# A change to a kernel

A Trainium2 kernel in raw Bass. Each change is traced through the code before it is run; then its result is given, and at the end why.

## The inputs

From the reference program:

~~~python
kernel_name = 'mk_vit_tower_cls_d2_tok_img768_r4_91ecee'
~~~

The reference program's inputs, by name, type and shape:

~~~text
x: float32 [32, 3, 64, 64]
cls_tok: float32 [1, 1, 192]
L0_tok_W: float32 [192, 768]
L0_attn_e: float32 [2, 512, 192]
L0_attn_p: float32 [2, 512, 192]
L0_attn_ln_w: float32 [192]
L0_attn_W_qk: float32 [12, 192]
L0_attn_W_o: float32 [192, 2304]
L0_attn_wte: float32 [50257, 192]
L0_ffn_attn_q: float32 [4, 192, 768]
L0_ffn_attn_k: float32 [4, 192, 768]
L0_ffn_attn_v: float32 [4, 192, 768]
L0_ffn_attn_o: float32 [4, 768, 192]
L0_ffn_ffn_wi: float32 [4, 192, 768]
L0_ffn_ffn_wo: float32 [4, 768, 192]
L0_ffn_ln1: float32 [4, 192]
L0_ffn_ln2: float32 [4, 192]
L0_ffn_ln_f: float32 [192]
L0_ffn_rel_emb: float32 [32, 12]
L0_ffn_gate_w: float32 [2, 192, 8]
L0_ffn_moe_w1: float32 [2, 8, 192, 768]
L0_ffn_moe_w2: float32 [2, 8, 768, 192]
L1_attn_A_real: float32 [64]
L1_attn_A_imag: float32 [64]
L1_attn_B: float32 [64, 192]
L1_attn_C: float32 [192, 64]
L1_ffn_wr: float32 [16, 192]
L1_ffn_w1: float32 [16, 768, 192]
L1_ffn_b1: float32 [16, 768]
L1_ffn_w2: float32 [16, 192, 768]
L1_ffn_b2: float32 [16, 192]
~~~

## The kernel

This version passes the check below. Parts that the changes do not touch are left out, as marked.

~~~python
from contextlib import ExitStack
import numpy as np
import concourse.bass as bass
from concourse import mybir
F32 = mybir.dt.float32
U32 = mybir.dt.uint32
ALU = mybir.AluOpType
ACT = mybir.ActivationFunctionType
AX = mybir.AxisListType
BATCH, SEQ, D = 32, 17, 192
TOK = BATCH * SEQ
IMGS = 7
TT = IMGS * SEQ
NT = 5
TPAD = NT * TT
LAST = TOK - (NT - 1) * TT
KD = D // 2
CH = TOK // 2
H = 12
DK = 64
HD = H * DK
FF = 768
FT = FF // 128
E0, E1 = 8, 16
LAYERS = 4
NPIX = 768
VOCAB = 50257
WROWS = 14
WCH = VOCAB // 128 // WROWS
WTAIL = VOCAB - WCH * WROWS * 128
WBUF = 4
W_PE = range(5, 8)
W_DVE = [j for j in range(WCH) if j not in W_PE]
NEG = -1.0e30
DT = 0.01
NSTATE = 64
def rows(g):
    return TT if g < NT - 1 else LAST
class Chain:
    def __init__(self, eng, sem):
        self.eng, self.sem, self.base, self.n = eng, sem, 0, 0
    def link(self, ins):
        self.n += 1
        ins.then_inc(self.sem, 1)
        self.eng.wait_ge(self.sem, self.base + self.n)
def build(nc, xst, w_tok, k2, cls, wte_main, wte_tail, ln_w, wqk, wot, causal, nreg, clsmask,
# ... lines 47 to 49 left out
    with ctx:
        def sb(name, shape, dt=F32):
            return ctx.enter_context(nc.sbuf_tensor(name, shape, dt))
        def sem(name):
            return ctx.enter_context(nc.semaphore(name))
        ps = ctx.enter_context(nc.psum_tensor("ps", [128, 8, 512], F32))
        res = sb("res", [TT, NT, D])
        hid = sb("hid", [TT, NT, D])
        xs = sb("xs", [TT, NT, D])
        xT = sb("xT", [KD, 2, TPAD])
        idn = sb("idn", [128, 128])
        mask_sb = sb("mask_sb", [TT, TT])
        biasM = sb("biasM", [TT, 12, TT])
        lnw_sb = sb("lnw_sb", [KD, 2, 1])
        ln1_sb = sb("ln1_sb", [KD, 2, LAYERS])
        ln2_sb = sb("ln2_sb", [KD, 2, LAYERS])
        lnc = [sb(f"lnc{i}", [KD, 2, 1]) for i in range(2)]
        idle = sb("idle", [TT, 1])
        stats = sb("stats", [TT, NT, 6])
        mv = sb("mv", [TT, NT, 2])
        rstd = sb("rstd", [TT, NT])
        mhalf = sb("mhalf", [TT, NT])
        prob = [sb(f"prob{i}", [TT, 12, TT]) for i in range(2)]
# ... lines 73 to 79 left out
        def w_part(i, *shape):
            n = shape[1] * shape[2]
            return wreg[0:shape[0], i:i + n].rearrange("p (a b) -> p a b", a=shape[1]), i + n
# ... lines 83 to 148 left out
        s_wot = sem("wot_in")
        wte_used = sem("wte_summed_dve")
        wte_used_pe = sem("wte_summed_pe")
        pe_sum_out = sem("pe_sum_out")
        zeroed = sem("zeroed")
        xp_ready = sem("xp_ready")
        fold_ready = sem("fold_ready")
        fold_out = sem("fold_out")
        tok_ready = sem("tok_ready")
        tok_out = sem("tok_out")
        n_stats = sem("norm_stats")
        n_rstd = sem("norm_rstd")
        n_scaled = sem("norm_scaled")
        n_T = sem("norm_transposed")
        n_outA = sem("norm_out_act")
        n_outD = sem("norm_out_dve")
        qs_ready = sem("qs_ready")
        a_s = sem("a_scores")
        a_masked = sem("a_masked")
        a_exp = sem("a_exp")
# ... lines 169 to 176 left out
        r_out = sem("rel_out")
# ... lines 178 to 204 left out
        o_out = sem("o_out")
# ... lines 206 to 208 left out
        y_out = sem("y_out")
# ... lines 210 to 223 left out
        p_chain = sem("pool_chain")
        fin = sem("fin")
        s_out = sem("out_stored")
        N_CONST = 15
        SCALE = 1.0 / float(np.sqrt(np.float32(D)))
        NORM_L = 3
        NORM_F = NORM_L + 2 * LAYERS
        def pos(h):
            return 6 * (h % 2) + h // 2
        block = ctx.enter_context(nc.Block())
        @block.sync
        def _(sp):
            sp.dma_start(wtok_sb[:, :, :], w_tok).then_inc(s_in, 16)
# ... lines 237 to 245 left out
            for dst, src in small:
                sp.dma_start(dst, src).then_inc(s_const, 16)
            for j in range(WCH):
                if j == 2:
                    sp.dma_start(wot_sb, wot).then_inc(s_wot, 16)
                if j >= WBUF:
                    if j - WBUF in W_PE:
# ... lines 253 to 256 left out
                if j == 6:
                    for dst, src in ((lnf_sb[:, :], ln_f.to_broadcast([TT, D])),
                                     (wr_sb[:, :, :], wr), (b2_sb[:, :], b2), (bt_sb[:, :, :], bt),
                                     (ct_sb[:, :], ct)):
                        sp.dma_start(dst, src).then_inc(s_cn2, 16)
            sp.wait_ge(zeroed, 2)
            sp.dma_start(part[0:WTAIL, len(W_DVE), :], wte_tail).then_inc(s_wtail, 16)
            sp.wait_ge(rbc_ready, 1)
            for L in range(LAYERS):
                lp, odd = divmod(L, 2)
                def load(dst, src, arrived, used, count):
                    if L:
                        sp.wait_ge(used, count)
                    sp.dma_start(dst, src[L]).then_inc(arrived, 16)
                load(wq_sb[:, :, :], wq, w_in["wq"], qk_ready, 12 * L)
                load(wk_sb[:, :, :], wk, w_in["wk"], qk_ready, 12 * L)
# ... lines 273 to 277 left out
                if odd:
# ... lines 279 to 281 left out
                    with sp.Fori(0, E0 // 2) as ep:
                        for u in range(2):
                            e = E0 * lp + 2 * ep + u
                            sp.wait_ge(up_ready[u], FT * (5 * lp + 1 + ep))
                            sp.dma_start(ew1_sb[u], ew1[bass.ds(e, 1)].rearrange("a p k f -> (a p) k f")).then_inc(e1_in[u], 16)
                            sp.wait_ge(down_ready[u], NT * (5 * lp + 1 + ep))
                            sp.dma_start(ew2_sb[u], ew2[bass.ds(e, 1)].rearrange("a p k f -> (a p) k f")).then_inc(e2_in[u], 16)
            with sp.Fori(0, E1 // 2) as ep:
                for u in range(2):
                    e = 2 * E0 + 2 * ep + u
                    sp.wait_ge(up_ready[u], FT * (5 * LAYERS // 2 + ep))
                    sp.dma_start(ew1_sb[u], ew1[bass.ds(e, 1)].rearrange("a p k f -> (a p) k f")).then_inc(e1_in[u], 16)
                    sp.wait_ge(down_ready[u], NT * (5 * LAYERS // 2 + ep))
                    sp.dma_start(eb1_sb[u][:, :], eb1[bass.ds(2 * ep + u, 1)].rearrange("a p f -> (a p) f")).then_inc(eb_in[u], 16)
                    sp.dma_start(ew2_sb[u], ew2[bass.ds(e, 1)].rearrange("a p k f -> (a p) k f")).then_inc(e2_in[u], 16)
            sp.wait_ge(fin, 1)
            for g in range(NT):
# ... lines 299 to 301 left out
        def _(pool):
            link = Chain(pool, p_chain)
            def norm_rstd(n):
                pool.wait_ge(n_stats, n + 1)
                nc.gpsimd.tensor_tensor(rstd[:, :], rstd[:, :], mhalf[:, :], ALU.pow).then_inc(n_rstd, 1)
            nc.gpsimd.memset(xp[:, :, :], 0.0).then_inc(zeroed, 1)
            nc.gpsimd.memset(part[:, len(W_DVE), :], 0.0).then_inc(zeroed, 1)
            nc.gpsimd.memset(mhalf[:, :], -0.5).then_inc(zeroed, 1)
            nc.gpsimd.memset(onesv[:, :], 1.0 / VOCAB).then_inc(zeroed, 1)
            nc.gpsimd.memset(ones[:, :], 1.0).then_inc(zeroed, 1)
            pool.wait_ge(s_in, 48)
            pool.wait_ge(zeroed, 5)
            for m in range(6):
                nc.gpsimd.tensor_copy(
# ... lines 316 to 318 left out
            norm_rstd(1)
            pool.wait_ge(s_const, 16 * N_CONST)
            pool.wait_ge(xp_ready, 6)
            for g in range(NT):
                if g == 0:
                    pool.wait_ge(n_outA, NT)
                    pool.wait_ge(n_outD, NT)
                if g == 1:
                    pool.wait_ge(r_ready, 1)
                if g >= 2:
                    pool.wait_ge(a_s, g - 1)
                for k in range(2):
                    nc.gpsimd.tensor_tensor(
                        qs[g % 2][:, k, :, :],
                        xT[:, k, g * TT:(g + 1) * TT].unsqueeze(1).to_broadcast([KD, H, TT]),
                        wqk_sb[:, k, :].unsqueeze(2).to_broadcast([KD, H, TT]), ALU.mult).then_inc(qs_ready, 1)
            pool.wait_ge(r_out, 1)
            for h in range(H):
                last = nc.gpsimd.tensor_tensor(
# ... lines 338 to 340 left out
                last.then_inc(biasm_ready, 1)
            pool.wait_ge(biasm_ready, H)
            pool.wait_ge(a_s, NT)
            for n, room in enumerate((kT[0][64:128, :, :], kT[1][0:64, :, :], qT[:, :, TOK:TPAD],
                                      kT[0][0:64, :, TOK:TPAD], kT[1][64:128, :, TOK:TPAD])):
                nc.gpsimd.memset(room, 0.0).then_inc(zero_kv, 1)
                pool.wait_ge(zero_kv, n + 1)
            norm_rstd(2)
            with pool.Fori(0, LAYERS) as L:
                norm_rstd(NORM_L + 2 * L)
                norm_rstd(NORM_L + 1 + 2 * L)
            for n in range(NORM_F, NORM_F + 3):
                norm_rstd(n)
        @block.scalar
        def _(act):
            def norm_out(v, col=None):
                for g in range(NT):
                    act.wait_ge(n_T, NT * v + g + 1)
                    src = ps[0:KD, 4 + g % 2, 0:TT]
                    dst = xT[:, 0, g * TT:(g + 1) * TT]
                    if col is None:
                        nc.scalar.activation(dst, src, ACT.Copy).then_inc(n_outA, 1)
                    else:
                        nc.scalar.activation(dst, src, ACT.Copy, scale=col[:, 0, :]).then_inc(n_outA, 1)
            def exps(i, scale):
                for h in range(H):
                    last = nc.scalar.activation(prob[i][:, pos(h), :], prob[i][:, pos(h), :], ACT.Exp,
                                                bias=nmx[i][:, h:h + 1], scale=scale,
                                                accum_out=rsum[i][:, h:h + 1])
                return last
            for f in range(6):
                act.wait_ge(fold_ready, f + 1)
                nc.scalar.activation(wfold[:, f, :], ps[:, f % 4, 0:D],
                                     ACT.Copy).then_inc(fold_out, 1)
            act.wait_ge(wte_used_pe, len(W_PE))
            nc.scalar.activation(pe_sum[:, :], ps[0:1, 0, 0:2 * D], ACT.Copy).then_inc(pe_sum_out, 1)
            act.wait_ge(s_const, 16 * N_CONST)
            norm_out(0, lnw_sb)
            for g in range(NT):
                act.wait_ge(a_masked, g + 1)
                exps(g % 2, SCALE).then_inc(a_exp, 1)
                for b in range(6):
                    act.wait_ge(a_p, 6 * g + b + 1)
                    nc.scalar.activation(po_sb[:, 2 * b:2 * b + 2, :].rearrange("p h d -> p (h d)"),
                                         ps[0:TT, 6 + b % 2, 0:2 * D], ACT.Copy).then_inc(a_pout, 1)
                for r in range(3):
                    act.wait_ge(a_T, 3 * g + r + 1)
                    nc.scalar.activation(probT[:, 4 * r:4 * r + 4, :].rearrange("p h t -> p (h t)"),
                                         ps[0:TT, 4 + r % 2, 0:4 * TT], ACT.Copy).then_inc(a_Tout, 1)
            act.wait_ge(avg_T, 1)
            nc.scalar.activation(avgB[:, :, :], ps[0:KD, 4, 0:2 * TT].rearrange("p (k t) -> p k t", k=2),
                                 ACT.Copy).then_inc(avg_out, 1)
            def hidden_out(j, u, func, bias=None):
                for f in range(FT):
                    act.wait_ge(up_ready[u], FT * j + f + 1)
                    b = 0.0 if bias is None else bias[:, f:f + 1]
                    nc.scalar.activation(hidden[u][:, f, :].rearrange("p (c n) -> p c n", c=2),
                                         ps[:, 2 * (f % 2):2 * (f % 2) + 2, 0:CH], func, bias=b).then_inc(hid_out, 1)
            act.wait_ge(zero_kv, 5)
            with act.Fori(0, LAYERS // 2) as lp:
                for odd in range(2):
                    L = 2 * lp + odd
                    norm_out(1 + 2 * L, lnc[0])
                    for m in range(6):
                        act.wait_ge(qk_ready, 12 * L + 2 * m + 1)
                        nc.scalar.activation(qT[:, m, 0:TOK].rearrange("p (c n) -> p c n", c=2),
                                             ps[:, 0:2, 0:CH], ACT.Copy).then_inc(q_out, 1)
                    for g in range(0, NT, 2):
                        act.wait_ge(v_ready, NT * L + g + 1)
                        nc.scalar.activation(v_sb[:, g, :].rearrange("p (c n) -> p c n", c=2),
                                             ps[0:TT, 4:6, 0:HD // 2], ACT.Copy).then_inc(v_outA, 1)
                    for g in range(-2, NT):
                        if g >= 0:
                            act.wait_ge(ctx_ready, NT * L + g + 1)
                            if g >= 1:
                                act.wait_ge(o_ready, NT * L + g)
                            nc.scalar.activation(
                                ctxT[:, :, :].rearrange("p m t -> p (m t)")[:, 0:4 * TT], ps[:, 6, 0:4 * TT],
                                ACT.Copy)
                            nc.scalar.activation(
                                ctxT[:, :, :].rearrange("p m t -> p (m t)")[:, 4 * TT:], ps[:, 7, 0:2 * TT],
                                ACT.Copy).then_inc(ctx_out, 1)
                        if g + 2 < NT:
                            act.wait_ge(s_max, NT * L + g + 3)
                            exps(g % 2, 1.0).then_inc(e_ready, 1)
                    norm_out(2 + 2 * L, lnc[1])
                    if odd:
                        act.wait_ge(g_mx, lp + 1)
                        nc.scalar.activation(gsm[:, 1, :], gsm[:, 0, :], ACT.Exp).then_inc(g_exp, 1)
                    hidden_out(5 * lp, odd, ACT.Relu)
                with act.Fori(0, E0 // 2) as ep:
                    for u in range(2):
                        hidden_out(5 * lp + 1 + ep, u, ACT.Gelu)
            norm_out(1 + 2 * LAYERS)
            norm_out(2 + 2 * LAYERS)
            act.wait_ge(g_mx, LAYERS // 2 + 1)
            for g in range(NT):
                nc.scalar.activation(cw[:, g, :], logit[:, g, :], ACT.Exp, bias=gsm[:, 0, g:g + 1],
                                     accum_out=gsm[:, 1, g:g + 1]).then_inc(g_exp, 1)
            act.wait_ge(cwT_ready, NT)
            nc.scalar.activation(cwT[:, 0:4 * TT], ps[0:E1, 2, 0:4 * TT], ACT.Copy).then_inc(cwT_out, 1)
            nc.scalar.activation(cwT[:, 4 * TT:], ps[0:E1, 3, 0:TT], ACT.Copy).then_inc(cwT_out, 1)
            with act.Fori(0, E1 // 2) as ep:
                for u in range(2):
                    act.wait_ge(eb_in[u], 16 * (ep + 1))
                    hidden_out(5 * LAYERS // 2 + ep, u, ACT.Gelu, eb1_sb[u])
        @block.vector
        def _(dve):
            chain = Chain(dve, d_chain)
            link = chain.link
            V = nc.vector
            def layer_norm(n, src, dst, eps, signal):
                for g in range(NT):
                    last = V.bn_stats(stats[:, g, :], src[:, g, :])
# ... lines 455 to 457 left out
                link(last)
                V.tensor_scalar(rstd[:, :], mv[:, :, 1], eps, None, ALU.add).then_inc(n_stats, 1)
                dve.wait_ge(n_rstd, n + 1)
                for g in range(NT):
                    ins = V.tensor_scalar(dst[:, g, :], src[:, g, :], mv[:, g, 0:1], rstd[:, g:g + 1],
                                          ALU.subtract, ALU.mult)
                    if signal:
                        ins.then_inc(n_scaled, 1)
                    elif g == NT - 1:
                        link(ins)
            def t5_norm(n, src, dst, signal):
                for g in range(NT):
                    last = V.tensor_tensor_reduce(out=dst[:, g, :], in0=src[:, g, :], in1=src[:, g, :], scale=1.0 / D,
                                                  scalar=0.0, op0=ALU.mult, op1=ALU.add, accum_out=mv[:, g, 1:2])
                link(last)
                V.tensor_scalar(rstd[:, :], mv[:, :, 1], 1e-6, None, ALU.add).then_inc(n_stats, 1)
                dve.wait_ge(n_rstd, n + 1)
                for g in range(NT):
                    ins = V.tensor_scalar(dst[:, g, :], src[:, g, :], rstd[:, g:g + 1], None, ALU.mult)
                    if signal:
                        ins.then_inc(n_scaled, 1)
                    elif g == NT - 1:
                        link(ins)
            def norm_out(v, col=None):
                for g in range(NT):
                    dve.wait_ge(n_T, NT * v + g + 1)
                    src = ps[0:KD, 6 + g % 2, 0:TT]
                    dst = xT[:, 1, g * TT:(g + 1) * TT]
                    if col is None:
                        V.tensor_copy(dst, src).then_inc(n_outD, 1)
                    else:
                        V.tensor_scalar(dst, src, col[:, 1, :], None, ALU.mult).then_inc(n_outD, 1)
            dve.wait_ge(s_const, 16 * N_CONST)
            c = lambda i: lam[:, i:i + 1]
# ... lines 492 to 510 left out
            def sum_wte(j):
                dve.wait_ge(s_wte[j % WBUF], 16 * (j // WBUF + 1))
                V.tensor_reduce(part[:, W_DVE.index(j), :], wte_sb[:, j % WBUF, :, :].rearrange("p r d -> p d r"),
                                AX.X, ALU.add).then_inc(wte_used, 1)
            for j in W_DVE[:5]:
                sum_wte(j)
            for g in range(NT):
                dve.wait_ge(tok_ready, g + 1)
                V.scalar_tensor_tensor(
                    out=res[:, g, :], in0=cls_sb[:, :], scalar=cmask_sb[:, 0:1],
                    in1=ps[0:TT, 4 + g % 4, 0:D], op0=ALU.mult, op1=ALU.add).then_inc(tok_out, 1)
            dve.wait_ge(tok_out, NT)
            layer_norm(0, res, xs, 1e-5, False)
            layer_norm(1, xs, xs, 1e-5, True)
            norm_out(0, lnw_sb)
            dve.wait_ge(r_ready, 1)
            V.tensor_copy(R_sb[:, :, :].rearrange("p t h -> p (t h)"), ps[0:TT, 7, 0:SEQ * H]).then_inc(r_out, 1)
            def masked_max0(g):
                i = g % 2
                dve.wait_ge(a_s, g + 1)
                if g >= 2:
                    dve.wait_ge(a_T, 3 * (g - 1))
                link(V.tensor_tensor(
                    prob[i][:, :, :].rearrange("p (c h) t -> p c h t", c=4),
                    ps[0:TT, 0:4, 0:3 * TT].rearrange("p c (h t) -> p c h t", h=3),
                    mask_sb[:, :].unsqueeze(1).unsqueeze(1).to_broadcast([TT, 4, 3, TT]), ALU.add))
                link(V.tensor_reduce(mx[i][:, :].rearrange("p (h c) -> p c h", c=2),
                                     prob[i][:, :, :].rearrange("p (c h) t -> p c h t", c=2), AX.X, ALU.max))
                V.tensor_scalar(nmx[i][:, :], mx[i][:, :], -SCALE, None, ALU.mult).then_inc(a_masked, 1)
            later = iter(W_DVE[5:])
            masked_max0(0)
            for g in range(NT):
                i = g % 2
                sum_wte(next(later))
                dve.wait_ge(a_exp, g + 1)
                link(V.reciprocal(rinv[:, :], rsum[i][:, :]))
                link(V.tensor_scalar(rinv[:, :], rinv[:, :], nreg_sb[:, 0:1], None, ALU.mult))
# ... lines 548 to 555 left out
                dve.wait_ge(a_y, g + 1)
                V.tensor_tensor(res[:, g, :], res[:, g, :], ps[0:TT, 5, 0:D], ALU.add).then_inc(a_yout, 1)
            for j in later:
                sum_wte(j)
            dve.wait_ge(wte_used, len(W_DVE))
            dve.wait_ge(s_wtail, 16)
            link(V.tensor_reduce(psum_all[:, :], part[:, :, :].rearrange("p j d -> p d j"), AX.X, ALU.add))
            dve.wait_ge(pe_sum_out, 1)
            link(V.tensor_tensor(psum_all[0:1, :], psum_all[0:1, :], pe_sum[:, 0:D], ALU.add))
            V.tensor_tensor(psum_all[0:1, :], psum_all[0:1, :], pe_sum[:, D:2 * D], ALU.add).then_inc(avg_sum, 1)
            dve.wait_ge(rbc_ready, 1)
            dve.wait_ge(a_yout, NT)
# ... lines 568 to 574 left out
            def gate_weights(v, width):
                for g in range(NT):
                    link(V.tensor_scalar(cwb[:, 0:width], iota_sb[:, 0:width], idf[:, g, 0:1], gsm[:, 2, g:g + 1],
                                         ALU.is_equal, ALU.mult))
                    link(V.tensor_scalar(cw[:, g, 0:width], iota_sb[:, 0:width], idf[:, g, 1:2], gsm[:, 3, g:g + 1],
                                         ALU.is_equal, ALU.mult))
                    ins = V.tensor_tensor(cw[:, g, 0:width], cw[:, g, 0:width], cwb[:, 0:width], ALU.add)
                    if g == NT - 1:
                        ins.then_inc(cw_ready, 1)
                        dve.wait_ge(cw_ready, v + 1)
                    else:
                        link(ins)
            def top2(src, width):
                V.memset(idle[:, :], 0.0)
                for g in range(NT):
                    last = V.max(top[:, g, :], src[:, g, 0:width])
                link(last)
                V.memset(idle[:, :], 0.0)
                for g in range(NT):
                    last = V.max_index(idx[:, g, :], top[:, g, :], src[:, g, 0:width])
                link(last)
                link(V.tensor_copy(idf[:, :, :], idx[:, :, 0:2]))
            def layer(lp, odd, base, per):
                L = 2 * lp + odd
                chain.base, chain.n = base, 0
                for w, src in enumerate((ln1_sb, ln2_sb)):
                    last = V.tensor_copy(lnc[w][:, :, :], src[:, :, bass.ds(L, 1)])
                link(last)
                t5_norm(NORM_L + 2 * L, hid, xs, True)
                norm_out(1 + 2 * L, lnc[0])
                for m in range(6):
                    dve.wait_ge(qk_ready, 12 * L + 2 * m + 2)
                    V.tensor_copy(kT[0][0:64, m, 0:TOK].rearrange("p (c n) -> p c n", c=2), ps[0:64, 2:4, 0:CH])
                    V.tensor_copy(kT[1][64:128, m, 0:TOK].rearrange("p (c n) -> p c n", c=2),
                                  ps[64:128, 2:4, 0:CH]).then_inc(k_out, 1)
                for g in range(1, NT, 2):
# ... lines 611 to 613 left out
                def masked_max(g):
                    i = g % 2
                    dve.wait_ge(s_ready, NT * L + g + 1)
                    ins = V.tensor_tensor(
                        prob[i][:, :, :].rearrange("p (c h) t -> p c (h t)", c=4), ps[0:TT, 0:4, 0:3 * TT],
                        biasM[:, :, :].rearrange("p (c h) t -> p c (h t)", c=4), ALU.add)
                    ins.then_inc(s_masked, 1)
                    dve.wait_ge(s_masked, NT * L + g + 1)
                    link(V.tensor_reduce(mx[i][:, :].rearrange("p (h c) -> p c h", c=2),
                                         prob[i][:, :, :].rearrange("p (c h) t -> p c h t", c=2), AX.X, ALU.max))
                    V.tensor_scalar(nmx[i][:, :], mx[i][:, :], -1.0, None, ALU.mult).then_inc(s_max, 1)
                def add_o(g):
                    dve.wait_ge(o_ready, NT * L + g + 1)
                    V.tensor_tensor(hid[:, g, :], hid[:, g, :], ps[0:TT, 7, 0:D], ALU.add).then_inc(o_out, 1)
                def normalise(g):
                    i = g % 2
                    dve.wait_ge(e_ready, NT * L + g + 1)
                    link(V.reciprocal(rinv[:, :], rsum[i][:, :]))
                    V.tensor_tensor(prob[i][:, :, :].rearrange("p (c h) t -> p c h t", c=2),
                                    prob[i][:, :, :].rearrange("p (c h) t -> p c h t", c=2),
                                    rinv[:, :].rearrange("p (h c) -> p c h", c=2).unsqueeze(3).to_broadcast([TT, 2, 6, TT]),
                                    ALU.mult).then_inc(p_ready, 1)
                masked_max(0)
                masked_max(1)
                normalise(0)
                for g in range(NT):
                    for r in range(3):
                        if r == 2 and g >= 1:
                            add_o(g - 1)
                        dve.wait_ge(at_ready, 3 * (NT * L + g) + r + 1)
                        V.tensor_copy(probT[:, 4 * r:4 * r + 4, :].rearrange("p h t -> p (h t)"),
                                      ps[0:TT, 4 + (15 * odd + 3 * g + r) % 2, 0:4 * TT]).then_inc(at_out, 1)
                    if g + 1 < NT:
                        normalise(g + 1)
                    if g + 2 < NT:
                        masked_max(g + 2)
                add_o(NT - 1)
                dve.wait_ge(o_out, NT * (L + 1))
                t5_norm(NORM_L + 1 + 2 * L, hid, xs, True)
                norm_out(2 + 2 * L, lnc[1])
                if odd:
                    dve.wait_ge(lg_ready, lp + 1)
                    V.tensor_copy(logit[:, :, 0:E0], ps[0:TT, 7, 0:NT * E0].rearrange(
                        "p (g e) -> p g e", g=NT)).then_inc(lg_out, 1)
                    dve.wait_ge(lg_out, lp + 1)
                    top2(logit, E0)
                    V.tensor_tensor(gsm[:, 0, :], top[:, :, 1], top[:, :, 0], ALU.subtract).then_inc(g_mx, 1)
                    dve.wait_ge(g_exp, lp + 1)
                    link(V.tensor_scalar(gsm[:, 4, :], gsm[:, 1, :], 1.0, None, ALU.add))
                    link(V.reciprocal(gsm[:, 2, :], gsm[:, 4, :]))
                    link(V.tensor_tensor(gsm[:, 3, :], gsm[:, 1, :], gsm[:, 2, :], ALU.mult))
                    gate_weights(lp, E0)
                add_ffn(10 * lp + odd, 5 * lp, odd)
                assert chain.n == per, (odd, chain.n)
            def add_ffn(t, j, u):
                for g in range(NT):
                    dve.wait_ge(down_ready[u], NT * j + g + 1)
                    r = rows(g)
                    V.tensor_tensor(hid[0:r, g, :], hid[0:r, g, :],
                                    ps[0:r, 4 + g % 4, 0:D], ALU.add).then_inc(y_out, 1)
                dve.wait_ge(y_out, NT * (t + 1))
                V.memset(idle[:, :], 0.0)
            def add_expert(t, j, u, e, dst):
                dve.wait_ge(y_out, NT * t)
                for g in range(NT):
                    dve.wait_ge(down_ready[u], NT * j + g + 1)
                    r = rows(g)
                    V.scalar_tensor_tensor(out=dst[0:r, g, :],
                                           in0=ps[0:r, 4 + g % 4, 0:D],
                                           scalar=cw[0:r, g, bass.ds(e, 1)], in1=dst[0:r, g, :],
                                           op0=ALU.mult, op1=ALU.add).then_inc(y_out, 1)
            base = chain.n
            PER = [2 + NT + NT + 1, 2 + NT + NT + 1 + 3 + 3 + 3 * NT - 1]
            with dve.Fori(0, LAYERS // 2) as lp:
                for odd in range(2):
                    layer(lp, odd, base + (PER[0] + PER[1]) * lp + PER[0] * odd, PER[odd])
                with dve.Fori(0, E0 // 2) as ep:
                    for u in range(2):
                        add_expert(10 * lp + 2 + 2 * ep + u, 5 * lp + 1 + ep, u, 2 * ep + u, hid)
            chain.base, chain.n = 0, base + (PER[0] + PER[1]) * (LAYERS // 2)
            dve.wait_ge(y_out, NT * 20)
            t5_norm(NORM_F, hid, xs, False)
            dve.wait_ge(s_cn2, 16 * 5)
# ... lines 697 to 718 left out
            for g in range(NT):
                dve.wait_ge(ss_y, g + 1)
                r = rows(g)
                V.tensor_tensor(res[0:r, g, :], res[0:r, g, :],
                                ps[0:r, 4 + g % 4, 0:D], ALU.add).then_inc(ss_yout, 1)
            dve.wait_ge(ss_yout, NT)
            layer_norm(NORM_F + 2, res, xs, 1e-5, True)
            norm_out(2 + 2 * LAYERS)
            dve.wait_ge(n_scaled, NT * (3 + 2 * LAYERS))
            for g in range(NT):
                last = V.tensor_tensor(res[:, g, :], res[:, g, :], xs[:, g, :], ALU.add)
            link(last)
            dve.wait_ge(lg_ready, LAYERS // 2 + 1)
            link(V.tensor_copy(logit[:, :, :], ps[0:TT, 0, 0:NT * E1].rearrange("p (g e) -> p g e", g=NT)))
            link(V.tensor_reduce(gsm[:, 5, :], logit[:, :, :], AX.X, ALU.max))
            V.tensor_scalar(gsm[:, 0, :], gsm[:, 5, :], -1.0, None, ALU.mult).then_inc(g_mx, 1)
            dve.wait_ge(g_exp, LAYERS // 2 + NT)
            link(V.reciprocal(gsm[:, 4, :], gsm[:, 1, :]))
            link(V.tensor_tensor(logit[:, :, :], cw[:, :, :],
# ... lines 738 to 743 left out
            for g in range(NT):
                dve.wait_ge(b2_ready, g + 1)
                r = rows(g)
                V.tensor_tensor(res[0:r, g, :], res[0:r, g, :], ps[0:r, 4 + g % 4, 0:D], ALU.add).then_inc(b2_out, 1)
            dve.wait_ge(b2_out, NT)
            with dve.Fori(0, E1 // 2) as ep:
                for u in range(2):
                    add_expert(20 + 2 * ep + u, 5 * LAYERS // 2 + ep, u, 2 * ep + u, res)
            dve.wait_ge(y_out, NT * 36)
            V.tensor_copy(lam[:, 14:15], lam[:, 13:14]).then_inc(fin, 1)
        @block.tensor
        def _(pe):
            T = nc.tensor
            def slot(g, n=TT):
                return ps[0:n, 4 + g % 4, 0:D]
            def tile(g, r=TT):
                return slice(g * TT, g * TT + r)
            def norm_transposes(v):
                for g in range(NT):
                    pe.wait_ge(n_scaled, NT * v + g + 1)
                    if g >= 2:
                        pe.wait_ge(n_outA, NT * v + g - 1)
                        pe.wait_ge(n_outD, NT * v + g - 1)
                    for k in range(2):
                        last = T.transpose(ps[0:KD, 4 + 2 * k + g % 2, 0:TT],
                                           xs[:, g, k * KD:(k + 1) * KD], idn[0:TT, 0:TT])
                    last.then_inc(n_T, 1)
            def normed(v):
                pe.wait_ge(n_outA, NT * (v + 1))
                pe.wait_ge(n_outD, NT * (v + 1))
            pe.wait_ge(s_in, 48)
# ... lines 775 to 793 left out
                for row in range(0, WROWS, 2):
                    last = T.matmul(ps[:, 0, 0:2 * D], ones[:, :],
                                    wte_sb[:, j % WBUF, row:row + 2, :].rearrange("p r d -> p (r d)"),
                                    start=(j == W_PE[0] and row == 0), stop=(j == W_PE[-1] and row == WROWS - 2))
                last.then_inc(wte_used_pe, 1)
            pe.wait_ge(s_const, 16 * N_CONST)
            norm_transposes(0)
            normed(0)
            for t in range(SEQ):
                last = T.matmul(ps[0:TT, 7, t * H:(t + 1) * H], oh_sb[:, t, :], rel_sb[:, :], start=True, stop=True)
            last.then_inc(r_ready, 1)
            def scores(g):
                pe.wait_ge(qs_ready, 2 * (g + 1))
                if g >= 1:
                    pe.wait_ge(a_masked, g)
                for h in range(H):
                    p = pos(h)
                    for k in range(2):
                        last = T.matmul(ps[0:TT, p // 3, (p % 3) * TT:(p % 3 + 1) * TT], qs[g % 2][:, k, h, :],
                                        qs[g % 2][:, k, h, :], start=(k == 0), stop=(k == 1))
                last.then_inc(a_s, 1)
            pe.wait_ge(pe_sum_out, 1)
            scores(0)
            pe.wait_ge(s_wot, 16)
            pe.wait_ge(r_out, 1)
            for g in range(NT):
                for b in range(6):
                    n = 6 * g + b
                    if n >= 2:
                        pe.wait_ge(a_pout, n - 1)
                    for k in range(2):
                        last = T.matmul(ps[0:TT, 6 + b % 2, 0:2 * D], xT[:, k, tile(g)],
                                        wot_sb[:, k, 2 * b:2 * b + 2, :].rearrange("p h d -> p (h d)"),
                                        start=(k == 0), stop=(k == 1))
                    last.then_inc(a_p, 1)
                if g + 1 < NT:
                    scores(g + 1)
                pe.wait_ge(a_norm, g + 1)
                for r in range(3):
                    if r == 1 and g >= 1:
                        pe.wait_ge(a_yout, g)
                    if r == 2:
# ... lines 836 to 839 left out
                    last.then_inc(a_T, 1)
                pe.wait_ge(a_Tout, 3 * (g + 1))
                pe.wait_ge(a_pout, 6 * (g + 1))
                for h in range(H):
                    last = T.matmul(ps[0:TT, 5, 0:D], probT[:, pos(h), :], po_sb[:, h, :], start=(h == 0), stop=(h == H - 1))
                last.then_inc(a_y, 1)
            pe.wait_ge(avg_sum, 1)
            for k in range(2):
                last = T.matmul(ps[0:KD, 4, k * TT:(k + 1) * TT], psum_all[:, k * KD:(k + 1) * KD], onesv[:, :],
                                start=True, stop=True)
            last.then_inc(avg_T, 1)
            pe.wait_ge(avg_out, 1)
            for h in range(H):
# ... lines 853 to 857 left out
            def up(t, u, w1):
                for f in range(FT):
                    if f >= 2:
                        pe.wait_ge(hid_out, FT * t + f - 1)
                    for c in range(2):
                        for k in range(2):
                            last = T.matmul(ps[:, 2 * (f % 2) + c, 0:CH], w1[:, k, f * 128:(f + 1) * 128],
                                            xT[:, k, c * CH:(c + 1) * CH], start=(k == 0), stop=(k == 1))
                    last.then_inc(up_ready[u], 1)
            def down(t, u, w2, first=False):
                if not first:
                    pe.wait_ge(y_out, NT * t)
                for g in range(NT):
                    if g == NT - 1:
                        pe.wait_ge(y_out, NT * t + 1)
                    for f in range(FT):
                        if g == 0:
                            pe.wait_ge(hid_out, FT * t + f + 1)
                        last = T.matmul(slot(g, rows(g)), hidden[u][:, f, tile(g, rows(g))], w2[:, f, :],
                                        start=(f == 0), stop=(f == FT - 1))
                    last.then_inc(down_ready[u], 1)
            with pe.Fori(0, LAYERS // 2) as lp:
                for odd in range(2):
                    L = 2 * lp + odd
# ... lines 882 to 907 left out
                    def scores2(g):
                        if g == 0:
                            pe.wait_ge(q_out, 6 * (L + 1))
                            pe.wait_ge(k_out, 6 * (L + 1))
                        else:
                            pe.wait_ge(s_masked, NT * L + g)
                        for h in range(H):
                            p = pos(h)
                            last = T.matmul(ps[0:TT, p // 3, (p % 3) * TT:(p % 3 + 1) * TT], qT[:, h // 2, tile(g)],
                                            kT[h % 2][:, h // 2, tile(g)], start=True, stop=True)
                        last.then_inc(s_ready, 1)
                    def project(g):
                        if g == 0:
                            pe.wait_ge(w_in["wo"], 16 * (L + 1))
                        pe.wait_ge(ctx_out, NT * L + g + 1)
                        if g >= 1:
                            pe.wait_ge(o_out, NT * L + g)
                        for m in range(6):
                            last = T.matmul(ps[0:TT, 7, 0:D], ctxT[:, m, :], wo_sb[:, m, :],
                                            start=(m == 0), stop=(m == 5))
                        last.then_inc(o_ready, 1)
# ... lines 929 to 1011 left out
def tables():
# ... lines 1013 to 1029 left out
    iota = np.tile(np.arange(E1, dtype=np.float32), (TT, 1))
    return dict(k2=k2.reshape(2, 128, 256).transpose(1, 0, 2), causal=causal, nreg=nreg, clsmask=clsmask,
                onehot=onehot, block_mask=block, ident=np.eye(128, dtype=np.float32), iota=iota)
def kernel(x, cls_tok, L0_tok_W, L0_attn_e, L0_attn_p, L0_attn_ln_w, L0_attn_W_qk, L0_attn_W_o, L0_attn_wte,
# ... lines 1034 to 1041 left out
    def halves(w):
        w = a(w)
        w = w.reshape(w.shape[:-2] + (2, KD, w.shape[-1]))
        return w.swapaxes(-3, -2)
    def sixths(w):
        w = a(w)
        w = w.reshape(w.shape[:-2] + (6, 128, w.shape[-1]))
        return w.swapaxes(-3, -2)
# ... lines 1050 to 1079 left out
    for name, v in ins.items():
        v = _np.ascontiguousarray(v)
        arrays[f"in_{name}"] = v
        args[name] = nc.dram_tensor(f"in_{name}", v.shape, _mybir.dt.from_np(v.dtype), kind="ExternalInput").ap()
    out = nc.dram_tensor("out", [TOK, D], _mybir.dt.float32, kind="ExternalOutput").ap()
# ... lines 1085 to 1088 left out
~~~

## The check

Each version is built for the chip and then run in the instruction-level simulator with its race detector on. The run must end, and the outputs must be finite and agree with the reference within bounds. A version can fail by a data race, a semaphore race, a deadlock, NaN or inf, wrong values, a read of memory that it has not written, or a refusal by the build. The simulator fills memory that was never written with NaN and refuses most reads of bytes that still belong to an earlier tile.

## Change 1, to the kernel above

~~~diff
--- before.py
+++ after.py
@@ -158,6 +158,8 @@
         tok_out = sem("tok_out")
         n_stats = sem("norm_stats")
         n_rstd = sem("norm_rstd")
+        t_stats = sem("tile_norm_stats")
+        t_rstd = sem("tile_norm_rstd")
         n_scaled = sem("norm_scaled")
         n_T = sem("norm_transposed")
         n_outA = sem("norm_out_act")
@@ -227,7 +229,7 @@
         N_CONST = 15
         SCALE = 1.0 / float(np.sqrt(np.float32(D)))
         NORM_L = 3
-        NORM_F = NORM_L + 2 * LAYERS
+        NORM_F = NORM_L + LAYERS // 2
         def pos(h):
             return 6 * (h % 2) + h // 2
         block = ctx.enter_context(nc.Block())
@@ -346,9 +348,13 @@
                 nc.gpsimd.memset(room, 0.0).then_inc(zero_kv, 1)
                 pool.wait_ge(zero_kv, n + 1)
             norm_rstd(2)
-            with pool.Fori(0, LAYERS) as L:
-                norm_rstd(NORM_L + 2 * L)
-                norm_rstd(NORM_L + 1 + 2 * L)
+            with pool.Fori(0, LAYERS // 2) as lp:
+                norm_rstd(NORM_L + lp)
+                for q in range(3):
+                    for g in range(NT):
+                        pool.wait_ge(t_stats, NT * (3 * lp + q) + g + 1)
+                        nc.gpsimd.tensor_tensor(rstd[:, g:g + 1], rstd[:, g:g + 1], mhalf[:, g:g + 1],
+                                                ALU.pow).then_inc(t_rstd, 1)
             for n in range(NORM_F, NORM_F + 3):
                 norm_rstd(n)
         @block.scalar
@@ -356,7 +362,7 @@
             def norm_out(v, col=None):
                 for g in range(NT):
                     act.wait_ge(n_T, NT * v + g + 1)
-                    src = ps[0:KD, 4 + g % 2, 0:TT]
+                    src = ps[0:KD, g % 2, 0:TT]
                     dst = xT[:, 0, g * TT:(g + 1) * TT]
                     if col is None:
                         nc.scalar.activation(dst, src, ACT.Copy).then_inc(n_outA, 1)
@@ -376,17 +382,23 @@
             nc.scalar.activation(pe_sum[:, :], ps[0:1, 0, 0:2 * D], ACT.Copy).then_inc(pe_sum_out, 1)
             act.wait_ge(s_const, 16 * N_CONST)
             norm_out(0, lnw_sb)
-            for g in range(NT):
-                act.wait_ge(a_masked, g + 1)
-                exps(g % 2, SCALE).then_inc(a_exp, 1)
+            def project0_out(g):
                 for b in range(6):
                     act.wait_ge(a_p, 6 * g + b + 1)
                     nc.scalar.activation(po_sb[:, 2 * b:2 * b + 2, :].rearrange("p h d -> p (h d)"),
                                          ps[0:TT, 6 + b % 2, 0:2 * D], ACT.Copy).then_inc(a_pout, 1)
+            project0_out(0)
+            act.wait_ge(a_masked, 1)
+            exps(0, SCALE).then_inc(a_exp, 1)
+            for g in range(NT):
                 for r in range(3):
                     act.wait_ge(a_T, 3 * g + r + 1)
                     nc.scalar.activation(probT[:, 4 * r:4 * r + 4, :].rearrange("p h t -> p (h t)"),
                                          ps[0:TT, 4 + r % 2, 0:4 * TT], ACT.Copy).then_inc(a_Tout, 1)
+                if g + 1 < NT:
+                    act.wait_ge(a_masked, g + 2)
+                    exps((g + 1) % 2, SCALE).then_inc(a_exp, 1)
+                    project0_out(g + 1)
             act.wait_ge(avg_T, 1)
             nc.scalar.activation(avgB[:, :, :], ps[0:KD, 4, 0:2 * TT].rearrange("p (k t) -> p k t", k=2),
                                  ACT.Copy).then_inc(avg_out, 1)
@@ -465,12 +477,18 @@
                         ins.then_inc(n_scaled, 1)
                     elif g == NT - 1:
                         link(ins)
+            def mean_square(src, dst, g):
+                return V.tensor_tensor_reduce(out=dst[:, g, :], in0=src[:, g, :], in1=src[:, g, :], scale=1.0 / D,
+                                              scalar=1e-6, op0=ALU.mult, op1=ALU.add, accum_out=rstd[:, g:g + 1])
+            def tile_stats(g):
+                mean_square(hid, xs, g).then_inc(t_stats, 1)
+            def tile_scale(q, g):
+                dve.wait_ge(t_rstd, NT * q + g + 1)
+                V.tensor_scalar(xs[:, g, :], hid[:, g, :], rstd[:, g:g + 1], None, ALU.mult).then_inc(n_scaled, 1)
             def t5_norm(n, src, dst, signal):
                 for g in range(NT):
-                    last = V.tensor_tensor_reduce(out=dst[:, g, :], in0=src[:, g, :], in1=src[:, g, :], scale=1.0 / D,
-                                                  scalar=0.0, op0=ALU.mult, op1=ALU.add, accum_out=mv[:, g, 1:2])
-                link(last)
-                V.tensor_scalar(rstd[:, :], mv[:, :, 1], 1e-6, None, ALU.add).then_inc(n_stats, 1)
+                    last = mean_square(src, dst, g)
+                last.then_inc(n_stats, 1)
                 dve.wait_ge(n_rstd, n + 1)
                 for g in range(NT):
                     ins = V.tensor_scalar(dst[:, g, :], src[:, g, :], rstd[:, g:g + 1], None, ALU.mult)
@@ -481,7 +499,7 @@
             def norm_out(v, col=None):
                 for g in range(NT):
                     dve.wait_ge(n_T, NT * v + g + 1)
-                    src = ps[0:KD, 6 + g % 2, 0:TT]
+                    src = ps[0:KD, 2 + g % 2, 0:TT]
                     dst = xT[:, 1, g * TT:(g + 1) * TT]
                     if col is None:
                         V.tensor_copy(dst, src).then_inc(n_outD, 1)
@@ -600,7 +618,8 @@
                 for w, src in enumerate((ln1_sb, ln2_sb)):
                     last = V.tensor_copy(lnc[w][:, :, :], src[:, :, bass.ds(L, 1)])
                 link(last)
-                t5_norm(NORM_L + 2 * L, hid, xs, True)
+                if not odd:
+                    t5_norm(NORM_L + lp, hid, xs, True)
                 norm_out(1 + 2 * L, lnc[0])
                 for m in range(6):
                     dve.wait_ge(qk_ready, 12 * L + 2 * m + 2)
@@ -625,6 +644,7 @@
                 def add_o(g):
                     dve.wait_ge(o_ready, NT * L + g + 1)
                     V.tensor_tensor(hid[:, g, :], hid[:, g, :], ps[0:TT, 7, 0:D], ALU.add).then_inc(o_out, 1)
+                    dve.wait_ge(o_out, NT * L + g + 1)
                 def normalise(g):
                     i = g % 2
                     dve.wait_ge(e_ready, NT * L + g + 1)
@@ -640,16 +660,19 @@
                     for r in range(3):
                         if r == 2 and g >= 1:
                             add_o(g - 1)
+                            tile_stats(g - 1)
                         dve.wait_ge(at_ready, 3 * (NT * L + g) + r + 1)
                         V.tensor_copy(probT[:, 4 * r:4 * r + 4, :].rearrange("p h t -> p (h t)"),
                                       ps[0:TT, 4 + (15 * odd + 3 * g + r) % 2, 0:4 * TT]).then_inc(at_out, 1)
+                    if g >= 1:
+                        tile_scale(3 * lp + 2 * odd, g - 1)
                     if g + 1 < NT:
                         normalise(g + 1)
                     if g + 2 < NT:
                         masked_max(g + 2)
                 add_o(NT - 1)
-                dve.wait_ge(o_out, NT * (L + 1))
-                t5_norm(NORM_L + 1 + 2 * L, hid, xs, True)
+                tile_stats(NT - 1)
+                tile_scale(3 * lp + 2 * odd, NT - 1)
                 norm_out(2 + 2 * L, lnc[1])
                 if odd:
                     dve.wait_ge(lg_ready, lp + 1)
@@ -663,15 +686,20 @@
                     link(V.reciprocal(gsm[:, 2, :], gsm[:, 4, :]))
                     link(V.tensor_tensor(gsm[:, 3, :], gsm[:, 1, :], gsm[:, 2, :], ALU.mult))
                     gate_weights(lp, E0)
-                add_ffn(10 * lp + odd, 5 * lp, odd)
+                add_ffn(10 * lp + odd, 5 * lp, odd, 3 * lp + 1)
                 assert chain.n == per, (odd, chain.n)
-            def add_ffn(t, j, u):
+            def add_ffn(t, j, u, q):
                 for g in range(NT):
                     dve.wait_ge(down_ready[u], NT * j + g + 1)
                     r = rows(g)
-                    V.tensor_tensor(hid[0:r, g, :], hid[0:r, g, :],
-                                    ps[0:r, 4 + g % 4, 0:D], ALU.add).then_inc(y_out, 1)
-                dve.wait_ge(y_out, NT * (t + 1))
+                    V.tensor_tensor(hid[0:r, g, :], hid[0:r, g, :], ps[0:r, 4 + g % 4, 0:D], ALU.add).then_inc(y_out, 1)
+                    if u == 0:
+                        dve.wait_ge(y_out, NT * t + g + 1)
+                        tile_stats(g)
+                        if g >= 1:
+                            tile_scale(q, g - 1)
+                if u == 0:
+                    tile_scale(q, NT - 1)
                 V.memset(idle[:, :], 0.0)
             def add_expert(t, j, u, e, dst):
                 dve.wait_ge(y_out, NT * t)
@@ -683,7 +711,7 @@
                                            scalar=cw[0:r, g, bass.ds(e, 1)], in1=dst[0:r, g, :],
                                            op0=ALU.mult, op1=ALU.add).then_inc(y_out, 1)
             base = chain.n
-            PER = [2 + NT + NT + 1, 2 + NT + NT + 1 + 3 + 3 + 3 * NT - 1]
+            PER = [1 + NT + NT, 1 + NT + NT + 3 + 3 + 3 * NT - 1]
             with dve.Fori(0, LAYERS // 2) as lp:
                 for odd in range(2):
                     layer(lp, odd, base + (PER[0] + PER[1]) * lp + PER[0] * odd, PER[odd])
@@ -765,7 +793,7 @@
                         pe.wait_ge(n_outA, NT * v + g - 1)
                         pe.wait_ge(n_outD, NT * v + g - 1)
                     for k in range(2):
-                        last = T.transpose(ps[0:KD, 4 + 2 * k + g % 2, 0:TT],
+                        last = T.transpose(ps[0:KD, 2 * k + g % 2, 0:TT],
                                            xs[:, g, k * KD:(k + 1) * KD], idn[0:TT, 0:TT])
                     last.then_inc(n_T, 1)
             def normed(v):
@@ -797,6 +825,7 @@
                                     start=(j == W_PE[0] and row == 0), stop=(j == W_PE[-1] and row == WROWS - 2))
                 last.then_inc(wte_used_pe, 1)
             pe.wait_ge(s_const, 16 * N_CONST)
+            pe.wait_ge(pe_sum_out, 1)
             norm_transposes(0)
             normed(0)
             for t in range(SEQ):
@@ -812,11 +841,7 @@
                         last = T.matmul(ps[0:TT, p // 3, (p % 3) * TT:(p % 3 + 1) * TT], qs[g % 2][:, k, h, :],
                                         qs[g % 2][:, k, h, :], start=(k == 0), stop=(k == 1))
                 last.then_inc(a_s, 1)
-            pe.wait_ge(pe_sum_out, 1)
-            scores(0)
-            pe.wait_ge(s_wot, 16)
-            pe.wait_ge(r_out, 1)
-            for g in range(NT):
+            def project0(g):
                 for b in range(6):
                     n = 6 * g + b
                     if n >= 2:
@@ -826,6 +851,11 @@
                                         wot_sb[:, k, 2 * b:2 * b + 2, :].rearrange("p h d -> p (h d)"),
                                         start=(k == 0), stop=(k == 1))
                     last.then_inc(a_p, 1)
+            pe.wait_ge(s_wot, 16)
+            pe.wait_ge(r_out, 1)
+            project0(0)
+            scores(0)
+            for g in range(NT):
                 if g + 1 < NT:
                     scores(g + 1)
                 pe.wait_ge(a_norm, g + 1)
@@ -843,6 +873,8 @@
                 for h in range(H):
                     last = T.matmul(ps[0:TT, 5, 0:D], probT[:, pos(h), :], po_sb[:, h, :], start=(h == 0), stop=(h == H - 1))
                 last.then_inc(a_y, 1)
+                if g + 1 < NT:
+                    project0(g + 1)
             pe.wait_ge(avg_sum, 1)
             for k in range(2):
                 last = T.matmul(ps[0:KD, 4, k * TT:(k + 1) * TT], psum_all[:, k * KD:(k + 1) * KD], onesv[:, :],
~~~

### Trace

1. The diff, hunk by hunk.
   - New semaphores `t_stats` and `t_rstd`. `NORM_F` goes from 11 to 5.
   - Pool's loop becomes 2 trips of one `norm_rstd` plus 3×5 one-column pows on `rstd`.
   - ACT `norm_out` reads banks 0-1 (was 4-5). The layer-0 ACT order becomes `project0_out(0)`, `exps(0)`, then per tile probT copies, `exps(g+1)`, `project0_out(g+1)`.
   - DVE gains `mean_square` (eps as `scalar`, sum into `rstd`), `tile_stats` and `tile_scale`; `t5_norm` loses its add. DVE `norm_out` reads banks 2-3.
   - `layer` calls `t5_norm` only if `not odd`; `add_o` waits on `o_out`; stats and scale are spread over attention tiles and over `add_ffn` for `u == 0`. `PER` shrinks.
   - PE transposes write banks 0-3; the `pe_sum_out` wait moves ahead of `norm_transposes(0)`; `project0` moves.

2. Semaphores of the norms. Whole norms take n = 0, 1, 2, then 3 and 4 (`NORM_L + lp`), then 5, 6, 7. Pool's order matches. Tile norms use q = 3lp (even attention), 3lp+1 (`add_ffn` at u=0) and 3lp+2 (odd attention), with waits NT*q+g+1: 1..5, 6..10, 11..15 for lp=0, and 16..30 for lp=1. DVE increments in that order. Per two layers `n_scaled` rises 5 + 5 + 5 + 5, as before, so the final `NT * (3 + 2 * LAYERS)` still holds.

3. `PER`. Even layer: 1 lnc link, 5 in `masked_max`, 5 in `normalise` = 1 + NT + NT. Odd layer adds 3 (`top2`), 3 (gsm) and 14 (`gate_weights`), matching the new list. The assert holds.

4. Is `rstd` safe column by column? `mean_square` writes column g and increments `t_stats`; Pool reads and rewrites it after its wait; DVE reads it after `t_rstd`. Before the next use of the column, DVE has passed `n_T` waits that depend on `n_scaled` of the earlier scale. `xs` tile g is written twice, with `t_rstd` between, and the earlier transposes reading it were awaited by DVE's previous `norm_out`. Operands are SBUF, legal on Pool. `scalar=1e-6` takes the place of 0.0 as the reduction's seed; the Trainium skill does not say how this form applies it, but any placement leaves an offset of at most about 2e-4 for 192 elements.

5. Banks 0-3 for norm 0. Bank 0 held the PE sums that ACT reads into `pe_sum`; the moved `pe_sum_out` wait covers that, and the fold copies precede it on ACT's FIFO. `scores(0)` reuses banks 0-3 after `normed(0)`. Bank 7 for `r_ready` was last read by the token add, complete before `n_scaled`.

6. Layer-0 order, looked at for a cycle. PE: `project0(0)`, `scores(0)`, then for g=0 `scores(1)` (needs `a_masked` 1), `a_norm` 1, transposes, `a_y`, `project0(1)`. ACT: `project0_out(0)` needs only `a_p`; `exps(0)` needs `a_masked` 1; the probT copies need `a_T` 1..3; then `exps(1)` needs `a_masked` 2. DVE lines 548 to 555 are left out, but `scores(1)` is issued before PE blocks on `a_norm`, so either placement of `masked_max0(1)` can run. `po_sb` is rewritten only after `a_p` 7, which PE issues after `a_y` of tile 0; the Trainium skill's TensorE page states that matmuls start and end in program order. For g=4 no further projection follows. No cycle appears.

7. Banks 0-3 inside the layers. Norm 2+2L: PE reaches its transposes after tile 4's attention, which needs `normalise(4)`, hence `masked_max(4)` has read the scores. Norm 1+2L on an odd layer: banks 0-3 were read by ACT `hidden_out`; `down` waits at g=0 for every `hid_out` up to FT*t+6, so those reads are over. Banks 4-7 of `down` are freed by `y_out`, which every `n_scaled` of the odd layer's first norm follows tile by tile.

8. The removed block: `t5_norm` at the start of the odd layer. It stood after
   `last = V.tensor_copy(lnc[w][:, :, :], src[:, :, bass.ds(L, 1)])` and `link(last)`.
   What else did that position order? ACT's reader is `nc.scalar.activation(dst, src, ACT.Copy, scale=col[:, 0, :])` with `col = lnc[0]`, and its only wait is `act.wait_ge(n_T, NT * v + g + 1)`. In the old code `n_T` came from transposes that waited for `n_scaled`, which DVE raised after the linked lnc copies. So `n_T` carried the order write lnc, then read lnc.

9. The same chain in the new code, lp=0, L=1, v = 1+2L = 3. PE's tile 0 waits `n_scaled` ≥ 16. That increment now comes from `tile_scale(1, 0)` inside even layer 0's `add_ffn`, at its g=1 iteration. Tile 4's increment (20) comes from `tile_scale(q, NT - 1)`, still in `add_ffn`. Only afterwards does DVE run `V.memset(idle...)`, return, enter `layer(lp, 1, ...)` and issue the two lnc copies for L=1. Hence `n_T` = 16..20 can all be reached with no lnc copy for L=1 even issued.

10. Does another line close it? ACT goes from `hidden_out(0, 0, ACT.Relu)` straight to `norm_out(3, lnc[0])`, with no wait between. PE finishes `down`, whose g=4 tile needs only `y_out` NT*t+1, then transposes. PE lines 882 to 907 are left out and the diff does not touch them. After the lnc copies DVE raises only `d_chain` by the link before blocking in its own `norm_out(3)` on `n_T`; a PE wait on that private chain could restore the order, and no printed line has one. The Trainium skill's overview says engines are independent processors ordered only by semaphores.

11. Consequence. ACT reads `lnc[0][:, 0, :]` (96 partitions, k=0) for L=1's tiles while DVE's copy of `ln1_sb[:, :, 1]` into `lnc[0]` is unordered with it. PE can transpose tile 0 while DVE is still on tiles 2 to 4 of `add_ffn`, so ACT may well take layer 0's weights. DVE's half (k=1) is ordered by its own link. `lnc[1]` is safe: its reader waits on `n_T` from attention's later scales. Even layers keep `t5_norm` after the copies and are safe.

12. Remaining places. The y_out wait dropped for u=1 is replaced by `add_expert`'s `dve.wait_ge(y_out, NT * t)`, t = 10lp+2. `t5_norm`'s single increment on the last reduction follows the strict FIFO of VectorE. Neither adds a fault.

13. Weighing. Counts, banks and deadlock candidates close. One fault remains: the per-layer norm weight in `lnc[0]` is read by ACT and written by DVE with nothing ordering them in odd layers. It exists on every schedule as a missing order, and the first encounter is layer 1. Stale weights would give wrong values, but the race detector should meet the pair first. The forecast is a data race.

Verdict before the run: it fails with a data race (chance of passing: 5 in 100).

### Result

The version failed with a data race.

~~~text
RaceCondition: Single-core race (core 0)
WRITE(lnc0) without proper synchronization with prior op READ(lnc0) which is Activation instruction #215, but this WRITE is only synchronized with Activation instructions through #213.
Prior Instruction I-864 : ACT Activation wait:S[norm_transposed]>=R[Activation_tmp_861] out=[dt.float32@xT_set+119:[[1190, 96], [1, 119]]] in=[dt.float32@ps_set+512:[[4096, 96], [1, 119]], 0, dt.float32@lnc0_set:[[2, 96], [1, 1]], 0] func=ActivationFunctionType.Copy  update:S[norm_out_act]++1
Current Instruction I-1828 : DVE TensorCopy out=[dt.float32@lnc0_set:[[2, 96], [1, 2]]] in=[dt.float32@ln1_sb_set:R[DVE_tmp_1833][[8, 96], [4, 2]]] 
~~~

## Trying a fix

Steps 9 to 11 found this. I-864 (Activation #215) reads `lnc[0]` for tile 1: xT+119, bank 1. I-1828, the DVE copy from `ln1_sb`, is synchronised only through #213. A separate count must order the copies before ACT's reads, because `n_T` no longer does.

~~~diff
--- before.py
+++ after.py
@@ -161,4 +161,5 @@
         t_stats = sem("tile_norm_stats")
         t_rstd = sem("tile_norm_rstd")
+        lnc_ready = sem("lnc_ready")
         n_scaled = sem("norm_scaled")
         n_T = sem("norm_transposed")
@@ -413,4 +414,5 @@
                 for odd in range(2):
                     L = 2 * lp + odd
+                    act.wait_ge(lnc_ready, L + 1)
                     norm_out(1 + 2 * L, lnc[0])
                     for m in range(6):
@@ -618,5 +620,6 @@
                 for w, src in enumerate((ln1_sb, ln2_sb)):
                     last = V.tensor_copy(lnc[w][:, :, :], src[:, :, bass.ds(L, 1)])
-                link(last)
+                last.then_inc(lnc_ready, 1)
+                dve.wait_ge(lnc_ready, L + 1)
                 if not odd:
                     t5_norm(NORM_L + lp, hid, xs, True)
@@ -712,5 +715,5 @@
                                            op0=ALU.mult, op1=ALU.add).then_inc(y_out, 1)
             base = chain.n
-            PER = [1 + NT + NT, 1 + NT + NT + 3 + 3 + 3 * NT - 1]
+            PER = [NT + NT, NT + NT + 3 + 3 + 3 * NT - 1]
             with dve.Fori(0, LAYERS // 2) as lp:
                 for odd in range(2):
~~~

ACT now waits for layer L's copies, and DVE reaches them only after `down_ready`, which follows ACT's earlier reads of both `lnc` tiles. The new wait closes no cycle, since `add_ffn` needs only ACT work issued before it. Each layer loses one link, so `PER` becomes 10 and 30. The remaining risks are the extra semaphore and a fault in left-out lines that this race hid; both look small. Chance of passing: 86 in 100.

The patched version passed the check.

The pass confirms the cure; the patched version was not run on a chip. "only after `down_ready`" is false for layer 0: its copies come first, with no earlier reads to protect. On even layers the new wait repeats what `n_T` already gives. On odd layers ACT gives up its early start on tiles 0 and 1 during `add_ffn`; PE's transposes keep theirs. "`n_T` no longer does" holds for tiles 0 and 1 only.

## Why change 1 failed

The deciding rule is the Trainium skill's overview page's: engines run in parallel and synchronize only through semaphores. In the first kernel `t5_norm` followed the linked copies, so `n_scaled`, and through it `n_T`, carried their order to ACT. By that rule a chip could read the stale weight too, depending on timing (not run).

The trace in hindsight. The forecast was right, by the true cause, which steps 8 to 10 decided. Step 9 goes too far with "`n_T` = 16..20": PE's tile 2 waits for `n_outD` 16, which DVE raises after the copies, so only 16 and 17, tiles 0 and 1, can come early. Step 10 rested on left-out PE lines; the message settles that doubt, since ACT's read of `lnc[0]` is the prior operation and DVE's copy the current one, so no wait held the read behind the copy. Step 11 repeats that overreach where it leaves the copy unordered with ACT's reads for all of L=1's tiles. Its stale read is shown for tile 1, because the read is the prior operation. The trace named no second fault. The reduction's seed in step 4 stayed untested by the failing run; the patched version keeps that line and passes.

To carry over. When a change moves a producer's semaphore increments earlier, list every other write that the old position put before them, such as a small per-layer weight copy read by another engine. Check that some chain of waits still orders each before its reader.
